# A change to a kernel

A Trainium2 kernel in raw Bass. Each change is traced through the code before it is run; then its result is given, and at the end why.

## The inputs

The reference program's inputs, by name, type and shape:

~~~text
L0_attn_h: float32 [2, 1024, 256]
L0_attn_Wq_c: float32 [256, 64]
L0_attn_Wq_up: float32 [64, 2048]
L0_attn_Wk: float32 [256, 128]
L0_attn_Wv: float32 [256, 128]
L0_attn_W_comp: float32 [4096, 128]
L0_attn_q_norm_w: float32 [128]
L0_attn_k_norm_w: float32 [128]
L0_attn_sink: float32 [16]
L0_attn_Wg: float32 [4, 512, 256]
L0_attn_Wo: float32 [1024, 256]
L0_ffn_weight: float32 [256, 256]
L0_ffn_bias: float32 [256]
~~~

## The kernel

This version passes the check below. Parts that the changes do not touch are left out, as marked.

~~~python
from contextlib import ExitStack
import concourse.bass as bass
import numpy as np
from concourse import mybir
BATCH, SEQ, HID = 2, 1024, 256
HEADS, D, QC = 16, 128, 64
BLK, WIN = 16, 64
ROPE = 64
GROUPS, INTER = 4, 256
CAP = 50.0
P = 128
NT = BATCH * SEQ // P
SPREAD = 2.0 ** 3.5
TPB = SEQ // P
NBLK = SEQ // BLK
PAIRS = HEADS // 2
KC = HID // P
VW = D + 1
SPAN = WIN + SEQ
SCALE = float(D) ** -0.5
TAB = 2 * ROPE
MASKED = -1e30
SUB = 8
CHUNKS = BATCH * TPB
# ... lines 25 to 38 left out
def build(nc, h, wqc, wqup, wk, wv, wcomp, qnw, knw, sink, wg, wo, fw, fb, rope_t, block_t, window_t, out):
    f32, bf16, i32 = mybir.dt.float32, mybir.dt.bfloat16, mybir.dt.int32
    f32r, f16 = mybir.dt.float32r, mybir.dt.float16
    ALU, ACT, AX = mybir.AluOpType, mybir.ActivationFunctionType, mybir.AxisListType
    h_v = h.rearrange("b (j p) c -> p (b j) c", p=P)
    out_v = out.rearrange("b s c -> (b s) c")
    ctx = ExitStack()
    with ctx:
        def sb(name, shape, dt=f32):
            return ctx.enter_context(nc.sbuf_tensor(name, shape, dt))
        def over(name, shape, dt=f32):
            with nc.sbuf_tensor(name, shape, dt) as room:
                return room
        def sem(name):
            return ctx.enter_context(nc.semaphore(name))
        H = sb("H", [P, NT, HID])
        ident = sb("ident", [P, P])
        rope_s = sb("rope_s", [P, TPB, TAB])
        level = sb("level", [P, P], bf16)
        wkv = over("wkv", [P, 2, KC, 2 * D], f32r)
        keep = sb("keep", [P, HEADS, WIN])
        wqup_p = sb("wqup_p", [P, 2, HEADS * D], f32r)
        xcT = sb("xcT", [P, NT * P], f32r)
        kT = sb("kT", [P, 2, BATCH * SPAN], f16)
        V = sb("V", [P, 2 * NT, VW])
        ckTs = sb("ckTs", [P, 2, BATCH * NBLK], f16)
        ckTv = sb("ckTv", [P, 2, BATCH * NBLK], f16)
        hT_low = over("hT_low", [P, KC, BATCH, SEQ], f32r)
        Weff = sb("Weff", [P, 2, HEADS, HID], f16)
        staged = sb("staged", [P, HEADS, HID])
        CW = sb("CW", [P, CHUNKS, HID])
        wqc2 = over("wqc2", [P, 2, KC, 2, QC], f32r)
        wfT = sb("wfT", [P, KC, HID])
        fb_s = sb("fb_s", [P, HID])
        sinkb = sb("sinkb", [P, HEADS])
        e0, e1w, skp, skm = (sb(n, [P, HEADS]) for n in ("e0", "e1w", "skp", "skm"))
        e1 = sb("e1", [P, PAIRS])
        qw, kw, wqk = (sb(n, [P, 1]) for n in ("qw", "kw", "wqk"))
        hT_high = over("hT_high", [P, KC, BATCH, SEQ], f32r)
        room_h, room_comp, room_wg = (sb(n, [P, w]) for n, w in (
            ("room_h", KC * BATCH * SEQ), ("room_comp", BLK * KC * D), ("room_wg", HEADS * INTER)))
        room_wgT = over("room_wgT", [P, KC * HEADS * P])
        cw_rows = nc.dram_tensor("cw_rows", (BATCH * NBLK, HEADS * HID), f32).ap()
        aoT = sb("aoT", [P, 2, 2, PAIRS, P], f16)
        ao16 = sb("ao16", [P, 2, PAIRS, 2, D], f16)
        hT = [hT_high, hT_low]
        hB = staged[:, :, :].rearrange("p h c -> p (h c)").rearrange("p (k m n) -> p k m n", k=KC, m=BLK)
        wcomp_s = room_comp[:, :].rearrange("p (m d) -> p m d", d=D)
        wg_s = room_wg[:, :].rearrange("p (f i) -> p f i", i=INTER)
        wgT = room_wgT[:, :].rearrange("p (k f) -> p k f", k=KC)
        room_wo, room_K = sb("room_wo", [P, GROUPS * KC * HID]), sb("room_K", [P, (NT + 1) * D])
        wo_s = room_wo[:, :].rearrange("p (k n) -> p k n", n=HID)
        K = room_K[:, :].rearrange("p (t d) -> p t d", d=D)
        total, norms = sb("total", [P, 8]), sb("norms", [P, 3])
        half, unit, o_inv = sb("half", [P, 1]), sb("unit", [P, 4]), sb("o_inv", [P, 1])
        v_unit, w_unit, v_inv, w_inv = (unit[:, n:n + 1] for n in range(4))
        ckn, ckw = sb("ckn", [P, 1]), sb("ckw", [P, 1])
        fsum, fscale, fthr, fthn = (sb(n, [P, 1]) for n in ("fsum", "fscale", "fthr", "fthn"))
        def part(room, start, pattern, size=HEADS * D, **axes):
            return room[:, start:start + size].rearrange(pattern, **axes)
        sq = part(room_wg, 0, "p (a d) -> p a d", d=D)
        sqk = part(room_wgT, 0, "p (a d) -> p a d", d=D)
        krt1, krt2 = (part(room_wgT, 2048 + 1024 * n, "p (a d) -> p a d", NT * ROPE, d=ROPE) for n in range(2))
        junk = keep[:, :, :].rearrange("p a q -> p (a q)")
        ck_sq = room_comp[:, 1024:1152]
        sq_first = part(staged[:, :, :].rearrange("p h c -> p (h c)"), 0, "p (a d) -> p a d", d=D)
        rt2 = part(room_comp, 3072, "p (a d) -> p a d", HEADS * ROPE, d=ROPE)
        wqup_s, rest = (CW[:, TPB * n:TPB * (n + 1), :].rearrange("p a n -> p (a n)") for n in range(2))
        fw_s = part(rest, 0, "p (k n) -> p k n", KC * HID, k=KC)
        wkv_s = part(rest, 512, "p (k n) -> p k n", KC * 2 * D, k=KC)
        wqc_s = part(rest, 1024, "p (k n) -> p k n", KC * QC, k=KC)
        ones = rest[:, 1280:1408]
        tables, window = rest[:, 1408:1408 + P + NBLK], rest[:, 1600:1664]
        fw_a, fw_b = (part(room_comp, 512 * n, "p (k n) -> p k n", KC * HID, k=KC) for n in range(2))
        E = part(room_comp, 0, "p (c a q) -> p c a q", c=2, q=WIN)
        Pm = part(room_wg, 0, "p (c a q) -> p c a q", c=2, q=WIN)
        ao = part(room_wg, 2048, "p (c a d) -> p c a d", c=2, d=D)
        qp = part(room_K, 0, "p (h a d) -> p h a d", h=2, d=D // 2).bitcast(f16)
        qT = part(room_h, 0, "p (h a q) -> p h a q", h=2, q=P // 2).bitcast(f16)
        Ec = part(room_h, 3072, "p (n a) -> p n a", HEADS * NBLK, a=HEADS)
        x1T = part(room_h, 2048, "p (k n) -> p k n", KC * P, k=KC)
        x1b = room_h[:, 2304:2560]
        below = room_h[:, 2560:3072].bitcast(bf16).rearrange("p (a n) -> p a n", n=NBLK)
        y, z, x1, res = (room_wo[:, HID * n:HID * (n + 1)] for n in range(4))
        PcT = part(room_wo, 1024, "p (a q) -> p a q", TPB * P, q=P)
        ssk = sb("ssk", [P, NT + 1])
        ssq = sb("ssq", [P, HEADS])
        mn, sc, rc = (room_K[:, 2048 + HEADS * n:2048 + HEADS * (n + 1)] for n in range(3))
        skr, skh = sb("skr", [P, 2, HEADS]), sb("skh", [P, 2, HEADS], bf16)
        dn, r8 = sb("dn", [P, PAIRS]), sb("r8", [P, PAIRS])
        bns, mv = sb("bns", [P, 2, 6]), sb("mv", [P, 2, 2])
        nx, ny, nu, nt = (sb(n, [P, NT + 2]) for n in ("nx", "ny", "nu", "nt"))
        PS = ctx.enter_context(nc.psum_tensor("PS", [P, 8 * 512], f32))
        def bank(b, n=1):
            return PS[:, 512 * b:512 * (b + n)]
        s_h = [sem(f"s_h{g}") for g in range(4)]
        s_tab, s_blk, s_comp, s_wg, s_wo, s_wk, s_wqc, s_wq, s_small = (sem(n) for n in (
            "s_tab", "s_blk", "s_comp", "s_wg", "s_wo", "s_wk", "s_wqc", "s_wq", "s_small"))
        s_id = sem("s_id")
        s_ps = sem("s_ps")
        s_eva, s_evd = sem("s_eva"), sem("s_evd")
        s_hi, s_lo = sem("s_hi"), sem("s_lo")
        s_wh, s_wl = sem("s_wh"), sem("s_wl")
        s_hh, s_hl, s_wp, s_wr = sem("s_hh"), sem("s_hl"), sem("s_wp"), sem("s_wr")
        s_kva, s_kvd, s_hp, s_ss, s_up = sem("s_kva"), sem("s_kvd"), sem("s_hp"), sem("s_ss"), sem("s_up")
        s_sq, s_ks, s_kr, s_kn = (sem(n) for n in (
            "s_sq", "s_ks", "s_kr", "s_kn"))
        s_fs, s_fw = sem("s_fs"), sem("s_fw")
        s_tot, s_unit, s_cks, s_ckn, s_small2, s_win, s_fth = (sem(n) for n in (
            "s_tot", "s_unit", "s_cks", "s_ckn", "s_small2", "s_win", "s_fth"))
        s_sm, s_e, s_keep = sem("s_sm"), sem("s_e"), sem("s_keep")
        s_cwa, s_cwd, s_cww, s_cwr = sem("s_cwa"), sem("s_cwd"), sem("s_cww"), sem("s_cwr")
        s_setp, s_sets, s_setd = sem("s_setp"), sem("s_sets"), sem("s_setd")
        p_q, p_sw, p_cs, p_o, p_pv, p_ct, p_xt, p_f = (sem(n) for n in (
            "p_q", "p_sw", "p_cs", "p_o", "p_pv", "p_ct", "p_xt", "p_f"))
        a_sq, a_tanh, a_es, a_ec, a_qt, a_ct, a_at, a_xt = (sem(n) for n in (
            "a_sq", "a_tanh", "a_es", "a_ec", "a_qt", "a_ct", "a_at", "a_xt"))
        d_nq, d_nl, g_rs = sem("d_nq"), sem("d_nl"), sem("g_rs")
        d_red, d_qn, d_rope, d_add, d_cmax, d_rc, d_ql, d_ao, d_fr, d_y = (sem(n) for n in (
            "d_red", "d_qn", "d_rope", "d_add", "d_cmax", "d_rc", "d_ql", "d_ao", "d_fr", "d_y"))
        g_mask, g_cn, g_al, g_rl, g_x1, g_xb, g_out = (sem(n) for n in (
            "g_mask", "g_cn", "g_al", "g_rl", "g_x1", "g_xb", "g_out"))
        s_out, s_qt, s_ah, s_al = sem("s_out"), sem("s_qt"), sem("s_ah"), sem("s_al")
        s_chain = sem("s_chain")
        def qbank(hf):
            return bank(2 * hf, 2)
        def ffn_bank(mid):
            return bank(7) if mid else bank(6)
        def wait(eng, s, value):
            if value > 0:
                eng.wait_ge(s, value)
        def groups(t):
            return t % TPB + 1
        def scores(t):
            return PS[:, 2048:3072].rearrange("p (b x) -> p b x", b=2)[:, :, 0:8 * SUB * groups(t)].rearrange(
                "p b (a n) -> p b a n", a=8)
        order = [("H", n) for n in range(4)]
        for n in (0, 2, 4, 6):
            order += [("KV", n), ("KV", n + 1)] + [("H", n + 4 + m) for m in range(2) if n < 4]
        G_H, G_KV = ([order.index((name, n)) for n in range(8)] for name in ("H", "KV"))
        NAMES = ("CK", 1), ("XC", 4), ("KT", 4), ("CKT", 1), ("WG", 8), ("SC", 1), ("FS", 1), ("WE", 8), ("CW", 8), ("FT", 1)
        starts = dict(zip((n for n, _ in NAMES), np.cumsum([16] + [c for _, c in NAMES]).tolist()))
        G_CK, G_XC, G_KT, G_CKT, G_WG, G_SC, G_FS, G_WE, G_CW, G_FT = starts.values()
        by_scalar = [g % 2 == 0 or G_WG <= g < G_WG + 8 if g < G_CW else g - G_CW not in (2, 4, 6) for g in range(G_FT + 1)]
        by_scalar[G_CK], by_scalar[G_SC], by_scalar[G_FS] = True, False, True
        def gbank(g):
            return bank(7 if g == G_FT else 4 + (g - G_XC) % 4 if g >= G_XC else g % 8)
        def ours(mine, start, n):
            return [g for g in range(n) if by_scalar[start + g] != bool(mine)]
        def before_in_bank(g):
            return g - 4 if g >= G_KT else g - 5 if g >= G_XC else g - 8
        def two(g):
            return gbank(g).rearrange("p (k n) -> p k n", k=2)
        def by_head(hf):
            return qbank(hf).rearrange("p (a d) -> p a d", d=D)
        def key_parts(g):
            if g == 4:
                return ckTs[:, 0, :], gbank(G_CKT)[:, 0:P], ckTs[:, 1, :]
            at = (g // 2) * SPAN + WIN + (g % 2) * 512
            return kT[:, 0, at:at + 512], gbank(G_KT + g), kT[:, 1, at:at + 512]
        def keys_values(eng, copy, signal, g):
            eng.wait_ge(s_ps, G_KV[g] + 1)
            t, kv = 2 * g, gbank(G_KV[g]).rearrange("p (t x d) -> p x t d", t=2, x=2)
            w = V[:, :, 0:D].rearrange("p (t c) d -> p c t d", c=2)
            n = 1 if (t + 2) % TPB == 0 else 2
            copy(K[:, t:t + 2, :], kv[:, 0, :, :])
            copy(w[:, 1, t:t + 2, :], kv[:, 1, :, :])
            copy(w[64:P, 0, t:t + 2, :], kv[0:64, 1, :, :])
            copy(w[0:64, 0, t + 1:t + 1 + n, :], kv[64:P, 1, 0:n, :]).then_inc(signal, 1)
        def by_block(g):
            return hB[:, :, :, 16 * g:16 * g + 16].rearrange("p k m n -> p k n m")
        def tokens(part, g):
            return hT[part][:, :, g // 4, (g % 4) * 256:(g % 4) * 256 + 256]
        def value_weights(eng, copy, mine):
            for g in ours(mine, G_CW, 8):
                eng.wait_ge(s_ps, G_CW + g + 1)
                copy(staged[:, 2 * g:2 * g + 2, :], two(G_CW + g)).then_inc(s_cwd if mine else s_cwa, 1)
# ... lines 216 to 238 left out
        PARTS = ((0, 0), (1, 0), (0, 1))
        def all_steps(body):
            for i in range(-1, NT + 2):
                body(i, *(0 <= i + 1 - n < NT for n in range(4)))
        block_ctx = ctx.enter_context(nc.Block())
        @block_ctx.sync
        def _(sp):
# ... lines 246 to 257 left out
            sp.dma_start(window, window_t).then_inc(s_win, 16)
            sp.dma_start(fw_s[:, :, :], fw.rearrange("(k p) n -> p k n", p=P)).then_inc(s_small2, 16)
            sp.dma_start(fb_s[:, :], fb.partition_broadcast(P)).then_inc(s_small2, 16)
            def queries(t):
                wait(sp, p_cs, t)
                for n, hf, ready in ((0, 0, a_qt), (0, 1, a_qt), (1, 0, d_ql), (1, 1, d_ql)):
                    heads = slice(8 * hf, 8 * hf + 8)
                    sp.wait_ge(ready, 2 * t + hf + 1)
                    sp.dma_start(qT[:, n, heads, :], qp[:, n, heads, :].rearrange("p a d -> p (a d)"),
                                 transpose=True).then_inc(s_qt, 16)
            def outputs(i):
                wait(sp, p_o, i)
                for n, ready in ((0, a_at), (1, g_al)):
                    sp.wait_ge(ready, 2 * i + 2)
                    for r in range(2):
                        sp.dma_start(aoT[:, n, r, :, :].rearrange("p a (c q) -> p (a c) q", q=WIN),
                                     ao16[r * WIN:(r + 1) * WIN, n, :, :, :].rearrange("p a c d -> p (a c d)"),
                                     transpose=True).then_inc(s_ah if n == 0 else s_al, 16)
            for i in range(-1, NT + 2):
# ... lines 277 to 287 left out
                if i >= 2:
                    sp.wait_ge(g_out, i - 1)
                    sp.dma_start(out_v[(i - 2) * P:(i - 1) * P, :], res[:, :]).then_inc(s_out, 16)
            sp.wait_ge(s_out, 16 * NT + 16)
        @block_ctx.tensor
        def _(pe):
            made = [0]
            def begin(g):
                assert g == made[0]
                copied(pe, before_in_bank(g))
                return gbank(g)
            def end(ins):
                ins.then_inc(s_ps, 1)
                made[0] += 1
# ... lines 302 to 304 left out
            def tokens_T(g):
                pe.wait_ge(s_h[g // 2], 16)
                b = begin(G_H[g])
                for k in range(KC):
                    for t in range(2):
                        last = nc.tensor.transpose(b[:, (2 * k + t) * P:(2 * k + t + 1) * P],
                                                   H[:, 2 * g + t, k * P:(k + 1) * P], ident[:, :])
                end(last)
            def keys_values_of(g):
                b = begin(G_KV[g])
                pe.wait_ge(s_hl, g + 1)
                for t in (2 * g, 2 * g + 1):
                    at = (t % TPB) * P
                    for k in range(KC):
                        for n, (hp, wp) in enumerate(PARTS):
                            last = nc.tensor.matmul(b[:, (t % 2) * 2 * D:(t % 2 + 1) * 2 * D], hT[hp][:, k, t // TPB, at:at + P],
                                                    wkv[:, wp, k, :], start=k == n == 0, stop=k == KC - 1 and n == 2)
                end(last)
# ... lines 323 to 347 left out
            def queries(t):
                for hf in range(2):
                    wait(pe, d_ql, 2 * t + hf - 1)
                    if hf:
                        wait(pe, a_ct, t - 1)
                    for n in (2 * hf, 2 * hf + 1):
                        for w in range(2):
                            last = nc.tensor.matmul(qbank(hf)[:, (n % 2) * 512:(n % 2 + 1) * 512], xcT[:, t * P:(t + 1) * P],
                                                    wqup_p[:, w, n * 512:(n + 1) * 512], start=w == 0, stop=w == 1)
                    last.then_inc(p_q, 1)
# ... lines 358 to 372 left out
            for g in range(8):
                b = begin(G_WG + g)
                for k in range(KC):
                    for f in range(2):
                        last = nc.tensor.transpose(b[:, (2 * k + f) * P:(2 * k + f + 1) * P],
                                                   wg_s[:, 2 * g + f, k * P:(k + 1) * P], ident[:, :])
                end(last)
            pe.wait_ge(s_tot, 8)
            b = begin(G_SC)
            end(nc.tensor.matmul(b[:, 0:8], ones[:, :], total[:, :], start=True, stop=True))
            pe.wait_ge(s_fs, 1)
            b = begin(G_FS)
            end(nc.tensor.matmul(b[:, 0:1], ones[:, :], fsum[:, :], start=True, stop=True))
            def output_weights():
                pe.wait_ge(s_wo, 16)
                for g in range(8):
                    copied(pe, G_WG + g)
                    b = begin(G_WE + g)
                    for f in range(2):
                        hd = 2 * g + f
                        for k in range(KC):
                            last = nc.tensor.matmul(b[:, f * HID:(f + 1) * HID], wgT[:, k, hd * P:(hd + 1) * P],
                                                    wo_s[:, (hd // GROUPS) * KC + k, :], start=k == 0, stop=k == KC - 1)
                    end(last)
            def ffn_weights():
                pe.wait_ge(s_fw, 1)
                b = begin(G_FT)
                for k in range(KC):
                    for o in range(KC):
                        last = nc.tensor.transpose(b[:, (2 * k + o) * P:(2 * k + o + 1) * P],
                                                   wfT[:, o, k * P:(k + 1) * P], ident[:, :])
                end(last)
            def value_weights():
                pe.wait_ge(s_setd, 1)
                for g in range(8):
                    copied(pe, G_WE + g)
                    b = begin(G_CW + g)
                    for f in range(2):
                        for n, (kp, wp) in enumerate(PARTS):
                            last = nc.tensor.matmul(b[:, f * HID:(f + 1) * HID], ckTv[:, kp, :], Weff[:, wp, 2 * g + f, :],
                                                    start=n == 0, stop=n == 2)
                    end(last)
            def step(i, front, mid, proj, ffn):
                if front:
                    t = i + 1
                    if t:
                        queries(t)
                if ffn:
                    pe.wait_ge(g_x1, i - 1)
                    wait(pe, d_fr, i - 2)
                    if not mid:
                        pe.wait_ge(d_ao, 2 * NT)
                    for k in range(KC):
                        last = nc.tensor.transpose(ffn_bank(mid)[:, HID + k * P:HID + (k + 1) * P],
                                                   x1[:, k * P:(k + 1) * P], ident[:, :])
                    last.then_inc(p_xt, 1)
                def feed_forward():
                    pe.wait_ge(a_xt, i - 1)
                    for k in range(KC):
                        last = nc.tensor.matmul(ffn_bank(mid)[:, HID:2 * HID], x1T[:, k, :], wfT[:, k, :],
                                                start=k == 0, stop=k == KC - 1)
                    last.then_inc(p_f, 1)
                if ffn and not mid:
                    feed_forward()
                if i == 0:
                    pe.wait_ge(s_lo, 9)
                    copied(pe, G_CW + 6)
                    copied(pe, G_CW + 7)
                    pe.wait_ge(s_sets, 1)
                    pe.wait_ge(s_setd, 2)
                if mid:
                    pe.wait_ge(s_qt, 64 * i + 64)
                    at = i * P + (i // TPB) * WIN
                    for u, b in enumerate((6, 4, 5, 6)):
                        wait(pe, *((a_tanh, 4 * i + 1) if u == 3 else (d_ao, 2 * i)))
                        c, hf = divmod(u, 2)
                        for n, (kp, qp) in enumerate(PARTS):
                            last = nc.tensor.matmul(bank(b), kT[:, kp, at + c * WIN:at + c * WIN + P],
                                                    qT[:, qp, 8 * hf:8 * hf + 8, c * WIN:(c + 1) * WIN],
                                                    start=n == 0, stop=n == 2)
                        last.then_inc(p_sw, 1)
                        if ffn and u == 1:
                            feed_forward()
                    first, n = (i // TPB) * NBLK, SUB * groups(i)
                    for hf in range(2):
                        pe.wait_ge(a_tanh, 4 * i + 2 + hf)
                        nc.tensor.matmul(bank(4 + hf)[:, 0:8 * n], level[:, :], below[:, 8 * hf:8 * hf + 8, NBLK - n:],
                                         start=True, stop=True)
                        for hd in range(8):
                            for kp, qp in PARTS:
                                last = nc.tensor.matmul(bank(4 + hf)[:, hd * n:hd * n + n - 1],
                                                        qT[:, qp, 8 * hf + hd, :], ckTs[:, kp, first:first + n - 1],
                                                        start=False, stop=True, skip_group_check=True)
# ... lines 466 to 471 left out
                def project_blocks(start, chunks):
                    if 0 in chunks:
                        pe.wait_ge(a_ct, t + 1)
                        if t == 0:
                            pe.wait_ge(s_cwr, 16)
                    end, last = groups(t) - 1, None
                    for g in chunks:
                        rows = P - HEADS if g == end else P
                        last = nc.tensor.matmul(o, PcT[0:rows, g, :], CW[0:rows, TPB * (t // TPB) + g, :],
                                                start=start and g == 0, stop=not start and g == end)
                    return last
                if proj:
                    t = i - 1
                    if i == 1:
                        copied(pe, G_FT)
                    wait(pe, d_y, t)
                    if ffn and mid:
                        pe.wait_ge(d_fr, t)
                    if not mid:
                        project_blocks(True, range(groups(t)))
                    pe.wait_ge(s_ah, 32 * t + 32)
                def project_high():
                    for hd in range(HEADS):
                        for wp in range(2):
                            last = nc.tensor.matmul(o, aoT[:, 0, hd % 2, hd // 2, :], Weff[:, wp, hd, :],
                                                    start=mid and hd == wp == 0, stop=False)
                    return last
                def project_low():
                    pe.wait_ge(s_al, 32 * t + 32)
                    for hd in range(HEADS):
                        last = nc.tensor.matmul(o, aoT[:, 1, hd % 2, hd // 2, :], Weff[:, 0, hd, :],
                                                start=False, stop=not mid and hd == HEADS - 1)
                    return last
# ... lines 505 to 509 left out
                def values(c):
# ... lines 511 to 513 left out
                    else:
                        pe.wait_ge(d_ao, 2 * i + 1)
                    for pr in (3, 4, 5, 0, 1, 2, 6, 7):
                        if c == 0 and pr in (0, 6):
# ... lines 518 to 531 left out
                def probs_T(n):
                    chunks = range(4 * n, min(4 * n + 4, groups(i)))
                    for g in chunks:
                        last = nc.tensor.transpose(bank(2 + n)[:, (g % 4) * P:(g % 4 + 1) * P],
                                                   Ec[:, SUB * g:SUB * (g + 1), :], ident[:, :])
                    if groups(i) - 1 in chunks:
                        last.then_inc(p_ct, 1)
                if mid:
                    pe.wait_ge(g_cn, i + 1)
                    if front:
                        pe.wait_ge(d_ql, 2 * i + 4)
                    probs_T(0)
                    probs_T(1)
            all_steps(step)
        @block_ctx.scalar
        def _(act):
            for n, w in enumerate((wk, wv)):
                act.dma_start(wkv_s[:, :, n * D:(n + 1) * D], w.rearrange("(k p) n -> p k n", p=P)).then_inc(s_wk, 16)
            act.dma_start(wqc_s[:, :, :], wqc.rearrange("(k p) n -> p k n", p=P)).then_inc(s_wqc, 16)
            def narrow(dst, src, s):
                nc.scalar.activation(dst, src, ACT.Copy).then_inc(s, 1)
            def evac(g, dst, src, scale=1.0):
                act.wait_ge(s_ps, g + 1)
                nc.scalar.mul(dst, src, scale).then_inc(s_eva, 1)
# ... lines 556 to 568 left out
            def squares(n, data):
                wait(act, s_tot, n)
                nc.scalar.activation(junk.rearrange("p (a d) -> p a d", d=data.shape[2]), data, ACT.Square,
                                     accum_out=total[:, n:n + 1]).then_inc(s_tot, 1)
            def latent(g):
                act.wait_ge(s_ps, G_XC + g + 1)
                nc.scalar.activation(xcT[0:QC, g * 512:(g + 1) * 512], gbank(G_XC + g)[0:QC, :],
                                     ACT.Copy).then_inc(s_hi, 1)
# ... lines 577 to 603 left out
            for g in range(8):
                evac(G_WG + g, wgT[:, :, 2 * g * P:2 * g * P + 256], two(G_WG + g))
            evac(G_FS, fscale[:, :], gbank(G_FS)[:, 0:1], 1.0 / (HID * HID))
            def square(t, hf):
                act.wait_ge(p_q, 2 * t + hf + 1)
                wait(act, d_red, 2 * t)
                wait(act, p_pv, 2 * t - 3 + hf)
                nc.scalar.activation((sq if t else sq_first)[:, 8 * hf:8 * hf + 8, :], by_head(hf), ACT.Square).then_inc(a_sq, 1)
            def query_high(t, hf):
                act.wait_ge(d_qn, 2 * t + hf + 1)
                wait(act, s_qt, 64 * t - 48 + 16 * hf)
                narrow(qp[:, 0, 8 * hf:8 * hf + 8, :], by_head(hf), a_qt)
            def output_weights():
                act.wait_ge(s_unit, 1)
                for g in range(8):
                    act.wait_ge(s_ps, G_WE + g + 1)
                    nc.scalar.mul(Weff[:, 0, 2 * g:2 * g + 2, :], two(G_WE + g), w_unit).then_inc(s_wh, 1)
                    if g in (4, 5):
                        act.wait_ge(s_ps, G_CKT + 1)
                        query_high(0, g - 4)
            def step(i, front, mid, proj, ffn):
                if front and i < 1:
                    square(i + 1, 0)
                if ffn:
                    act.wait_ge(p_xt, i - 1)
                    narrow(x1T[:, :, :], ffn_bank(mid)[:, HID:2 * HID].rearrange("p (k n) -> p k n", k=KC), a_xt)
                if front:
                    square(i + 1, 1)
                if i == -1:
                    output_weights()
                if i == 0:
                    act.wait_ge(s_fw, 1)
                if mid:
                    for u, b in enumerate((6, 4, 5, 6)):
                        c, hf = divmod(u, 2)
                        if hf == 0:
                            wait(act, g_mask, 2 * i + c - 1)
                        act.wait_ge(p_sw, 4 * i + u + 1)
                        nc.scalar.activation(E[:, c, 8 * hf:8 * hf + 8, :], bank(b).rearrange("p (a q) -> p a q", q=WIN),
                                             ACT.Tanh, scale=1.0 / CAP).then_inc(a_tanh, 1)
                    for c in range(2):
                        act.wait_ge(a_tanh, 4 * i + 2 * c + 2)
                        nc.scalar.activation(E[:, c, :, :], E[:, c, :, :], ACT.Exp, scale=CAP).then_inc(a_es, 1)
                if mid:
                    if i == 0:
                        evac(G_FT, wfT[:, :, :], two(G_FT))
                    act.wait_ge(d_cmax, i + 1)
                    wait(act, p_ct, i)
                    n = SUB * groups(i)
                    for hd in range(HEADS):
                        last = nc.scalar.activation(Ec[:, 0:n, hd], bank(4 + hd // 8)[:, (hd % 8) * n:(hd % 8 + 1) * n], ACT.Exp,
                                                    bias=mn[:, hd:hd + 1], accum_out=sc[:, hd:hd + 1])
                        if hd % 8 == 7:
                            last.then_inc(a_ec, 1)
                if front and i >= 0:
                    query_high(i + 1, 0)
                    query_high(i + 1, 1)
                if i == -1:
                    value_weights(act, lambda dst, src: nc.scalar.mul(dst, src, v_unit), 0)
                if mid:
                    def output_high(c):
                        act.wait_ge(d_ao, 2 * i + c + 1)
                        wait(act, s_ah, 32 * i)
                        narrow(ao16[:, 0, :, c, :], ao[:, c, :, :], a_at)
                    output_high(0)
                    act.wait_ge(p_ct, i + 1)
                    n = groups(i)
                    narrow(PcT[:, 0:n, :], bank(2, 2)[:, 0:n * P].rearrange("p (a q) -> p a q", q=P), a_ct)
                    if i + 2 < NT:
                        square(i + 2, 0)
                    output_high(1)
            all_steps(step)
        @block_ctx.vector
        def _(dve):
            V_ = nc.vector
            since = [0]
            def link(ins):
                ins.then_inc(s_chain, 1)
                since[0] += 1
                dve.wait_ge(s_chain, since[0])
            def after_link():
                dve.wait_ge(s_chain, since[0])
            def chained(ins):
                ins.then_inc(s_chain, 1)
                since[0] += 1
# ... lines 689 to 708 left out
            def rsqrt(*rooms):
                for n in range(10):
                    rsqrt_part(n, *rooms)
                after_link()
            def evac(g, dst, src, scale=None):
                dve.wait_ge(s_ps, g + 1)
                if scale is None:
                    V_.tensor_copy(dst, src).then_inc(s_evd, 1)
                else:
                    V_.tensor_scalar(dst, src, scale, None, ALU.mult).then_inc(s_evd, 1)
# ... lines 719 to 723 left out
            dve.wait_ge(s_wp, 1)
            V_.tensor_tensor(wkv[:, 1, :, :], wkv_s[:, :, :], wkv[:, 0, :, :].bitcast(f32), ALU.subtract).then_inc(s_wr, 1)
            dve.wait_ge(s_wp, 2)
            V_.tensor_tensor(wqc2[:, 1, :, :, :], wqc_s.unsqueeze(2).to_broadcast([P, KC, 2, QC]), wqc2[:, 0, :, :, :].bitcast(f32),
                             ALU.subtract).then_inc(s_wr, 1)
            for name, g in order:
                if name == "H":
                    dve.wait_ge(s_hh, g + 1)
                    V_.tensor_tensor(tokens(1, g), two(G_H[g]), tokens(0, g).bitcast(f32), ALU.subtract).then_inc(s_hl, 1)
                elif g % 2:
                    keys_values(dve, V_.tensor_copy, s_kvd, g)
            dve.wait_ge(s_small, 48)
            V_.scalar_tensor_tensor(wqk[:, :], qw[:, :], SPREAD ** -0.5, kw[:, :], ALU.mult, ALU.mult).then_inc(s_sm, 1)
            link(V_.tensor_scalar(skm[:, :], sinkb[:, :], 0.0, None, ALU.max))
            V_.tensor_tensor(skp[:, :], sinkb[:, :], skm[:, :], ALU.subtract).then_inc(s_sm, 1)
            copied(dve, G_KV[6])
            dve.wait_ge(s_tab, 16)
# ... lines 741 to 743 left out
            dve.wait_ge(s_sq, 1)
            V_.tensor_reduce(ssk[:, 0:NT], sqk, AX.X, ALU.add).then_inc(s_ss, 1)
            dve.wait_ge(s_ss, 1)
            link(V_.tensor_scalar(nx[:, 0:NT], ssk[:, 0:NT], 1.0 / D, 1e-6, ALU.mult, ALU.add))
# ... lines 748 to 750 left out
            def latent_low(g):
                dve.wait_ge(s_hi, g + 1)
                V_.tensor_tensor(xcT[QC:P, g * 512:(g + 1) * 512], gbank(G_XC + g)[0:QC, :],
                                 xcT[0:QC, g * 512:(g + 1) * 512].bitcast(f32), ALU.subtract).then_inc(s_lo, 1)
            latent_low(0)
            copied(dve, G_CK)
            link(V_.tensor_tensor(ck_sq, K[:, NT, :], K[:, NT, :], ALU.mult))
            link(V_.tensor_reduce(ssk[:, NT:], ck_sq, AX.X, ALU.add))
            V_.tensor_scalar(ckw[:, :], ssk[:, NT:], 1.0 / D, 1e-6, ALU.mult, ALU.add).then_inc(s_cks, 1)
            V_.tensor_tensor(K[:, 0:NT, :], K[:, 0:NT, :], ny[:, 0:NT].unsqueeze(2).to_broadcast([P, NT, D]),
                             ALU.mult).then_inc(s_kn, 1)
# ... lines 762 to 765 left out
            for g in range(4):
                dve.wait_ge(s_hi, 5 + g)
                hi, src, lo = key_parts(g)
                V_.scalar_tensor_tensor(lo, src, wqk[:, 0:1], hi, ALU.mult, ALU.subtract).then_inc(s_lo, 1)
            dve.wait_ge(s_ps, G_CKT + 1)
            hi, src, lo = key_parts(4)
            link(V_.tensor_scalar(ckTv[:, 0, :], src, kw[:, 0:1], None, ALU.mult))
            V_.scalar_tensor_tensor(ckTv[:, 1, :], src, kw[:, 0:1], ckTv[:, 0, :], ALU.mult, ALU.subtract).then_inc(s_setd, 1)
            dve.wait_ge(s_hi, 9)
            V_.scalar_tensor_tensor(lo, src, wqk[:, 0:1], hi, ALU.mult, ALU.subtract).then_inc(s_lo, 1)
            dve.wait_ge(s_small2, 32)
            V_.tensor_reduce(fsum[:, :], fw_s[:, :, :], AX.XY, ALU.add, apply_absolute_value=True).then_inc(s_fs, 1)
            dve.wait_ge(s_sets, 2)
            left = sinkb
# ... lines 780 to 809 left out
            V_.memset(nu[:, :], -0.5).then_inc(s_setd, 1)
            link(V_.memset(nx[:, :], 1.0))
            def weights_rest(*groups):
                for g in groups:
                    dve.wait_ge(s_wh, g + 1)
                    V_.scalar_tensor_tensor(Weff[:, 1, 2 * g:2 * g + 2, :], two(G_WE + g), w_unit,
                                            Weff[:, 0, 2 * g:2 * g + 2, :], ALU.mult, ALU.subtract).then_inc(s_wl, 1)
            NORM1, NORM2 = HEADS, HEADS + 1
            def step(i, front, mid, proj, ffn):
                first = i == -1
                t = i + 1
                if front:
                    for hf in range(2):
                        dve.wait_ge(a_sq, 2 * t + hf + 1)
                        V_.tensor_reduce(ssq[:, 8 * hf:8 * hf + 8], (sq if t else sq_first)[:, 8 * hf:8 * hf + 8, :], AX.X, ALU.add).then_inc(d_red, 1)
                    dve.wait_ge(d_red, 2 * t + 2)
                    V_.tensor_scalar(nx[:, 0:HEADS], ssq[:, :], SPREAD / D, SPREAD * 1e-6, ALU.mult, ALU.add).then_inc(d_nq, 1)
                if ffn:
                    dve.wait_ge(p_f, i - 1)
                    dve.wait_ge(g_xb, i - 1)
                    wait(dve, g_out, i - 2)
                    V_.tensor_tensor(z[:, :], ffn_bank(mid)[:, HID:2 * HID], x1b, ALU.add).then_inc(d_fr, 1)
                    dve.wait_ge(d_fr, i - 1)
                    chained(V_.bn_stats(bns[:, 1, :], z[:, :]))
                tab = rope_s[:, t % TPB:t % TPB + 1, :]
                def rope_products(hf):
                    heads = slice(8 * hf, 8 * hf + 8)
                    q_rope = by_head(hf)[:, :, 0:ROPE]
                    V_.tensor_tensor(rt2[:, heads, :], q_rope, tab[:, :, ROPE:].to_broadcast([P, 8, ROPE]), ALU.mult)
                    V_.tensor_tensor(q_rope, q_rope, tab[:, :, 0:ROPE].to_broadcast([P, 8, ROPE]), ALU.mult).then_inc(d_rope, 1)
                if front:
                    rope_products(0)
                if first:
                    weights_rest(0)
                if mid:
                    dve.wait_ge(p_cs, i + 1)
                    wait(dve, a_ec, 2 * i)
                    V_.tensor_reduce(mn[:, :].rearrange("p (b a) -> p b a", b=2), scores(i), AX.X, ALU.max,
                                     negate=True).then_inc(d_cmax, 1)
                if front:
                    rope_products(1)
                if first:
                    weights_rest(1)
                if front:
                    for hf in range(2):
                        heads = slice(8 * hf, 8 * hf + 8)
                        dve.wait_ge(d_rope, 2 * t + hf + 1)
                        for half in range(2):
                            dst, src = (slice(32 * x, 32 * x + 32) for x in (half, 1 - half))
                            last = V_.tensor_tensor(by_head(hf)[:, :, dst], by_head(hf)[:, :, dst], rt2[:, heads, src], ALU.add)
                        last.then_inc(d_add, 1)
                if first:
                    weights_rest(2)
                if front:
                    dve.wait_ge(g_rs, t + 1)
                    for hf in range(2):
                        heads = slice(8 * hf, 8 * hf + 8)
                        dve.wait_ge(d_add, 2 * t + hf + 1)
                        V_.tensor_tensor(by_head(hf), by_head(hf),
                                         ny[:, heads].unsqueeze(2).to_broadcast([P, 8, D]), ALU.mult).then_inc(d_qn, 1)
                if first:
                    weights_rest(3, 4)
                def divide(c):
# ... lines 873 to 875 left out
                    def split(x):
                        return x[:, 0:6].rearrange("p (k n) -> p k n", k=2), x[:, 6:8]
                    for pv, d, e in zip((full[:, :, :, D], third[:, :, D]), split(dn), split(e1)):
                        chained(V_.tensor_tensor(d, pv, e, ALU.add))
                    if c == 0:
                        dve.wait_ge(a_ec, 2 * i + 2)
                        wait(dve, g_cn, i)
                        V_.reciprocal(rc[:, :], sc[:, :]).then_inc(d_rc, 1)
                    after_link()
                    link(V_.reciprocal(r8[:, :], dn[:, :]))
                    wait(dve, g_al, 2 * i + c - 1)
                    for o, pv, r in ((ao[:, c, 0:6, :].rearrange("p (k n) d -> p k n d", k=2), full[:, :, :, 0:D],
                                      split(r8)[0].unsqueeze(3).to_broadcast([P, 2, 3, D])),
                                     (ao[:, c, 6:8, :], third[:, :, 0:D], split(r8)[1].unsqueeze(2).to_broadcast([P, 2, D]))):
                        last = V_.tensor_tensor(o, pv, r, ALU.mult)
                    last.then_inc(d_ao, 1)
                    dve.wait_ge(d_ao, 2 * i + c + 1)
                def query_rest(hf):
                    heads = slice(8 * hf, 8 * hf + 8)
                    dve.wait_ge(a_qt, 2 * i + 3 + hf)
                    wait(dve, s_qt, 64 * i + 48 + 16 * hf)
                    V_.tensor_tensor(qp[:, 1, heads, :], by_head(hf), qp[:, 0, heads, :], ALU.subtract).then_inc(d_ql, 1)
                if mid:
                    divide(0)
# ... lines 900 to 906 left out
                if proj:
                    dve.wait_ge(p_o, i)
                    wait(dve, g_x1, i - 1)
                    V_.scalar_tensor_tensor(y[:, :], bank(7)[:, 0:HID], o_inv[:, 0:1], H[:, i - 1, :], ALU.mult,
                                            ALU.add).then_inc(d_y, 1)
                    dve.wait_ge(d_y, i)
                    chained(V_.bn_stats(bns[:, 0, :], y[:, :]))
                if proj or ffn:
# ... lines 915 to 919 left out
                    V_.tensor_scalar(nx[:, HEADS + sets.start:HEADS + sets.stop], mv[:, sets, 1], 1e-5, None,
                                     ALU.add).then_inc(d_nl, 1)
                if i == -1:
                    value_weights(dve, lambda dst, src: V_.tensor_scalar(dst, src, v_unit, None, ALU.mult), 1)
# ... lines 924 to 927 left out
        def _(pool):
            G = nc.gpsimd
            G.memset(ident[:, :], 0.0).then_inc(s_setp, 1)
            for bt in range(BATCH):
                last = G.memset(kT[:, :, bt * SPAN:bt * SPAN + WIN], 0.0)
            last.then_inc(s_setp, 1)
            pool.wait_ge(s_setp, 2)
            G.affine_select(out=ident[:, :], in_=ident[:, :], compare_op=ALU.not_equal, fill=1.0,
                            base=0, pattern=[[-1, P]], channel_multiplier=1).then_inc(s_id, 1)
            for g in range(8):
                pool.wait_ge(s_hl, g + 1)
                G.tensor_tensor(by_block(g), *(tokens(n, g).bitcast(f32).rearrange("p k (n m) -> p k n m", m=BLK) for n in range(2)),
                                ALU.add).then_inc(s_hp, 1)
            G.memset(half[:, :], -0.5).then_inc(s_setp, 1)
            for g in range(6, 8):
# ... lines 943 to 945 left out
                t = slice(bt * TPB, bt * TPB + TPB)
                G.tensor_tensor(krt2[:, t, 0:32], K[:, t, 32:64], rope_s[:, :, 96:128], ALU.mult)
                last = G.tensor_tensor(krt2[:, t, 32:64], K[:, t, 0:32], rope_s[:, :, 64:96], ALU.mult)
            last.then_inc(s_kr, 1)
            pool.wait_ge(s_up, 1)
            G.tensor_tensor(wqup_p[:, 1, :], wqup_s[:, :], wqup_p[:, 0, :].bitcast(f32), ALU.subtract).then_inc(s_up, 1)
            pool.wait_ge(s_cks, 1)
            pool.wait_ge(s_setp, 3)
            G.tensor_tensor(ckn[:, :], ckw[:, :], half[:, :], ALU.pow).then_inc(s_ckn, 1)
            pool.wait_ge(s_tot, 8)
            pool.wait_ge(s_win, 16)
            pool.wait_ge(s_e, 1)
            G.tensor_tensor(keep[:, :, :], window.unsqueeze(1).to_broadcast([P, HEADS, WIN]),
                            e0[:, :].unsqueeze(2).to_broadcast([P, HEADS, WIN]), ALU.mult).then_inc(s_keep, 1)
            copied(pool, G_FS)
            G.tensor_scalar(fthr[:, :], fscale[:, :], 1e-10, 0.5, ALU.add, ALU.mult).then_inc(s_fth, 1)
            pool.wait_ge(s_fth, 1)
            G.tensor_scalar(fthn[:, :], fthr[:, :], -1.0, None, ALU.mult).then_inc(s_fth, 1)
            G.tensor_scalar(fw_a[:, :, :], fw_s[:, :, :], fthr[:, 0:1], fscale[:, 0:1], ALU.is_gt, ALU.mult)
            pool.wait_ge(s_fth, 2)
            G.tensor_scalar(fw_b[:, :, :], fw_s[:, :, :], fthn[:, 0:1], fscale[:, 0:1], ALU.is_lt, ALU.mult).then_inc(s_fth, 1)
            pool.wait_ge(s_fth, 3)
            G.tensor_tensor(wfT[:, :, :], fw_a[:, :, :], fw_b[:, :, :], ALU.subtract).then_inc(s_fw, 1)
            def step(i, front, mid, proj, ffn):
                t = i + 1
                def output_low(c):
                    pool.wait_ge(a_at, 2 * i + c + 1)
                    wait(pool, s_al, 32 * i)
                    G.tensor_tensor(ao16[:, 1, :, c, :], ao[:, c, :, :], ao16[:, 0, :, c, :], ALU.subtract).then_inc(g_al, 1)
                def mask(c):
                    if i == c == 0:
                        pool.wait_ge(s_keep, 1)
                    pool.wait_ge(a_es, 2 * i + c + 1)
                    if c == 0 and front:
                        pool.wait_ge(d_red, 2 * t + 2)
                    wait(pool, p_pv, 2 * i + c - 1)
                    G.tensor_tensor(Pm[:, c, :, :], E[:, c, :, :], keep[:, :, :], ALU.mult).then_inc(g_mask, 1)
                if i == -1:
                    pool.wait_ge(s_setd, 2)
                if front:
                    pool.wait_ge(d_nq, t + 1)
                    G.tensor_tensor(ny[:, 0:HEADS], nx[:, 0:HEADS], nu[:, 0:HEADS], ALU.pow).then_inc(g_rs, 1)
                if mid:
                    mask(0)
                if mid:
                    mask(1)
                    pool.wait_ge(d_rc, i + 1)
                    wait(pool, p_ct, i)
                    n = SUB * groups(i) - 1
                    G.tensor_tensor(Ec[:, 0:n, :], Ec[:, 0:n, :], rc[:, :].unsqueeze(1).to_broadcast([P, n, HEADS]),
                                    ALU.mult).then_inc(g_cn, 1)
                    output_low(0)
                if proj or ffn:
                    both = slice(HEADS if proj else HEADS + 1, HEADS + 2 if ffn else HEADS + 1)
                    pool.wait_ge(d_nl, i)
                    G.tensor_tensor(ny[:, both], nx[:, both], nu[:, both], ALU.pow).then_inc(g_rl, 1)
                    pool.wait_ge(g_rl, i)
                if proj:
                    wait(pool, p_xt, i - 1)
                    G.tensor_scalar(x1[:, :], y[:, :], mv[:, 0, 0:1], ny[:, HEADS:HEADS + 1], ALU.subtract,
                                    ALU.mult).then_inc(g_x1, 1)
                    pool.wait_ge(g_x1, i)
                    wait(pool, d_fr, i - 1)
                    G.tensor_tensor(x1b, x1[:, :], fb_s[:, :], ALU.add).then_inc(g_xb, 1)
                if mid:
                    output_low(1)
                if ffn:
                    pool.wait_ge(s_out, 16 * i - 16)
                    G.tensor_scalar(res[:, :], z[:, :], mv[:, 1, 0:1], ny[:, HEADS + 1:HEADS + 2], ALU.subtract,
                                    ALU.mult).then_inc(g_out, 1)
            all_steps(step)
_INS = ["L0_attn_h", "L0_attn_Wq_c", "L0_attn_Wq_up", "L0_attn_Wk", "L0_attn_Wv", "L0_attn_W_comp",
        "L0_attn_q_norm_w", "L0_attn_k_norm_w", "L0_attn_sink", "L0_attn_Wg", "L0_attn_Wo",
        "L0_ffn_weight", "L0_ffn_bias"]
def kernel(**inputs):
# ... lines 1021 to 1028 left out
    args = [nc.dram_tensor(n, a.shape, _mybir.dt.from_np(a.dtype), kind="ExternalInput").ap()
            for n, a in arrays.items()]
    out = nc.dram_tensor("out", (BATCH, SEQ, HID), _mybir.dt.float32, kind="ExternalOutput").ap()
# ... lines 1032 to 1034 left out
~~~

## The check

Each version is built for the chip and then run in the instruction-level simulator with its race detector on. The run must end, and the outputs must be finite and agree with the reference within bounds. A version can fail by a data race, a semaphore race, a deadlock, NaN or inf, wrong values, a read of memory that it has not written, or a refusal by the build. The simulator fills memory that was never written with NaN and refuses most reads of bytes that still belong to an earlier tile. The race detector takes semaphore waits and drains, with what follows from them, as order. Queue order serves between TensorE's matmuls and transposes, except in the row-tile case below; on another engine it does not order a compute instruction's write after an earlier compute instruction's read, whatever the distance. It also counts as data races, when nothing orders them, two engines on one PSUM bank and 32-partition quadrant, reads included; two matmuls from different row tiles of one tiling mode into one bank and quadrant; and two Pool instructions in which different Q7 cores both read or both write the same 16 partitions, the cores being counted from each operand's start partition. A wait on an engine's compute instruction covers its earlier compute instructions. Most reads of SBUF or PSUM bytes last written under another tensor's name are refused, padding included.

## Change 1, to the kernel above

~~~diff
--- before.py
+++ after.py
@@ -68,7 +68,7 @@
         staged = sb("staged", [P, HEADS, HID])
         CW = sb("CW", [P, CHUNKS, HID])
         wqc2 = over("wqc2", [P, 2, KC, 2, QC], f32r)
-        wfT = sb("wfT", [P, KC, HID])
+        wfT = sb("wfT", [P, KC, HID], f16)
         fb_s = sb("fb_s", [P, HID])
         sinkb = sb("sinkb", [P, HEADS])
         e0, e1w, skp, skm = (sb(n, [P, HEADS]) for n in ("e0", "e1w", "skp", "skm"))
@@ -116,7 +116,8 @@
         qp = part(room_K, 0, "p (h a d) -> p h a d", h=2, d=D // 2).bitcast(f16)
         qT = part(room_h, 0, "p (h a q) -> p h a q", h=2, q=P // 2).bitcast(f16)
         Ec = part(room_h, 3072, "p (n a) -> p n a", HEADS * NBLK, a=HEADS)
-        x1T = part(room_h, 2048, "p (k n) -> p k n", KC * P, k=KC)
+        x1T = part(room_h, 2048, "p (x k n) -> p x k n", KC * P, x=2, k=KC).bitcast(f16)
+        ternary = part(room_h, 3584, "p (k n) -> p k n", KC * HID, k=KC)
         x1b = room_h[:, 2304:2560]
         below = room_h[:, 2560:3072].bitcast(bf16).rearrange("p (a n) -> p a n", n=NBLK)
         y, z, x1, res = (room_wo[:, HID * n:HID * (n + 1)] for n in range(4))
@@ -154,8 +155,8 @@
         a_sq, a_tanh, a_es, a_ec, a_qt, a_ct, a_at, a_xt = (sem(n) for n in (
             "a_sq", "a_tanh", "a_es", "a_ec", "a_qt", "a_ct", "a_at", "a_xt"))
         d_nq, d_nl, g_rs = sem("d_nq"), sem("d_nl"), sem("g_rs")
-        d_red, d_qn, d_rope, d_add, d_cmax, d_rc, d_ql, d_ao, d_fr, d_y = (sem(n) for n in (
-            "d_red", "d_qn", "d_rope", "d_add", "d_cmax", "d_rc", "d_ql", "d_ao", "d_fr", "d_y"))
+        d_red, d_qn, d_rope, d_add, d_cmax, d_rc, d_ql, d_ao, d_fr, d_y, d_xl = (sem(n) for n in (
+            "d_red", "d_qn", "d_rope", "d_add", "d_cmax", "d_rc", "d_ql", "d_ao", "d_fr", "d_y", "d_xl"))
         g_mask, g_cn, g_al, g_rl, g_x1, g_xb, g_out = (sem(n) for n in (
             "g_mask", "g_cn", "g_al", "g_rl", "g_x1", "g_xb", "g_out"))
         s_out, s_qt, s_ah, s_al = sem("s_out"), sem("s_qt"), sem("s_ah"), sem("s_al")
@@ -400,7 +401,7 @@
                 for k in range(KC):
                     for o in range(KC):
                         last = nc.tensor.transpose(b[:, (2 * k + o) * P:(2 * k + o + 1) * P],
-                                                   wfT[:, o, k * P:(k + 1) * P], ident[:, :])
+                                                   ternary[:, o, k * P:(k + 1) * P], ident[:, :])
                 end(last)
             def value_weights():
                 pe.wait_ge(s_setd, 1)
@@ -427,10 +428,11 @@
                                                    x1[:, k * P:(k + 1) * P], ident[:, :])
                     last.then_inc(p_xt, 1)
                 def feed_forward():
-                    pe.wait_ge(a_xt, i - 1)
+                    pe.wait_ge(d_xl, i - 1)
                     for k in range(KC):
-                        last = nc.tensor.matmul(ffn_bank(mid)[:, HID:2 * HID], x1T[:, k, :], wfT[:, k, :],
-                                                start=k == 0, stop=k == KC - 1)
+                        for n in range(2):
+                            last = nc.tensor.matmul(ffn_bank(mid)[:, HID:2 * HID], x1T[:, n, k, :], wfT[:, k, :],
+                                                    start=k == n == 0, stop=k == KC - 1 and n == 1)
                     last.then_inc(p_f, 1)
                 if ffn and not mid:
                     feed_forward()
@@ -626,7 +628,7 @@
                     square(i + 1, 0)
                 if ffn:
                     act.wait_ge(p_xt, i - 1)
-                    narrow(x1T[:, :, :], ffn_bank(mid)[:, HID:2 * HID].rearrange("p (k n) -> p k n", k=KC), a_xt)
+                    narrow(x1T[:, 0, :, :], ffn_bank(mid)[:, HID:2 * HID].rearrange("p (k n) -> p k n", k=KC), a_xt)
                 if front:
                     square(i + 1, 1)
                 if i == -1:
@@ -825,12 +827,9 @@
                     dve.wait_ge(d_red, 2 * t + 2)
                     V_.tensor_scalar(nx[:, 0:HEADS], ssq[:, :], SPREAD / D, SPREAD * 1e-6, ALU.mult, ALU.add).then_inc(d_nq, 1)
                 if ffn:
-                    dve.wait_ge(p_f, i - 1)
-                    dve.wait_ge(g_xb, i - 1)
-                    wait(dve, g_out, i - 2)
-                    V_.tensor_tensor(z[:, :], ffn_bank(mid)[:, HID:2 * HID], x1b, ALU.add).then_inc(d_fr, 1)
-                    dve.wait_ge(d_fr, i - 1)
-                    chained(V_.bn_stats(bns[:, 1, :], z[:, :]))
+                    dve.wait_ge(a_xt, i - 1)
+                    V_.tensor_tensor(x1T[:, 1, :, :], ffn_bank(mid)[:, HID:2 * HID].rearrange("p (k n) -> p k n", k=KC),
+                                     x1T[:, 0, :, :], ALU.subtract).then_inc(d_xl, 1)
                 tab = rope_s[:, t % TPB:t % TPB + 1, :]
                 def rope_products(hf):
                     heads = slice(8 * hf, 8 * hf + 8)
@@ -839,6 +838,14 @@
                     V_.tensor_tensor(q_rope, q_rope, tab[:, :, 0:ROPE].to_broadcast([P, 8, ROPE]), ALU.mult).then_inc(d_rope, 1)
                 if front:
                     rope_products(0)
+                if ffn:
+                    dve.wait_ge(p_f, i - 1)
+                    dve.wait_ge(g_xb, i - 1)
+                    wait(dve, g_out, i - 2)
+                    V_.scalar_tensor_tensor(z[:, :], ffn_bank(mid)[:, HID:2 * HID], fscale[:, 0:1], x1b, ALU.mult,
+                                            ALU.add).then_inc(d_fr, 1)
+                    dve.wait_ge(d_fr, i - 1)
+                    chained(V_.bn_stats(bns[:, 1, :], z[:, :]))
                 if first:
                     weights_rest(0)
                 if mid:
@@ -961,11 +968,11 @@
             G.tensor_scalar(fthr[:, :], fscale[:, :], 1e-10, 0.5, ALU.add, ALU.mult).then_inc(s_fth, 1)
             pool.wait_ge(s_fth, 1)
             G.tensor_scalar(fthn[:, :], fthr[:, :], -1.0, None, ALU.mult).then_inc(s_fth, 1)
-            G.tensor_scalar(fw_a[:, :, :], fw_s[:, :, :], fthr[:, 0:1], fscale[:, 0:1], ALU.is_gt, ALU.mult)
+            G.tensor_scalar(fw_a[:, :, :], fw_s[:, :, :], fthr[:, 0:1], 1.0, ALU.is_gt, ALU.mult)
             pool.wait_ge(s_fth, 2)
-            G.tensor_scalar(fw_b[:, :, :], fw_s[:, :, :], fthn[:, 0:1], fscale[:, 0:1], ALU.is_lt, ALU.mult).then_inc(s_fth, 1)
+            G.tensor_scalar(fw_b[:, :, :], fw_s[:, :, :], fthn[:, 0:1], 1.0, ALU.is_lt, ALU.mult).then_inc(s_fth, 1)
             pool.wait_ge(s_fth, 3)
-            G.tensor_tensor(wfT[:, :, :], fw_a[:, :, :], fw_b[:, :, :], ALU.subtract).then_inc(s_fw, 1)
+            G.tensor_tensor(ternary[:, :, :], fw_a[:, :, :], fw_b[:, :, :], ALU.subtract).then_inc(s_fw, 1)
             def step(i, front, mid, proj, ffn):
                 t = i + 1
                 def output_low(c):
~~~

### Trace

1. Hunks in order.
 - `wfT` becomes f16, 1,024 bytes per partition instead of 2,048.
 - `x1T` becomes `[P, 2, KC, 128]` f16 in `room_h` 2048..2304. `ternary` is f32 at `room_h` 3584..4096.
 - Semaphore `d_xl` is added.
 - G_FT transposes read `ternary`.
 - `feed_forward` waits on `d_xl` and runs 4 f16 matmuls.
 - ACT narrows into `x1T[:, 0]`.
 - DVE writes `x1T[:, 1]`. The `z` block moves after `rope_products(0)` and multiplies by `fscale`.
 - Pool writes 0/1 masks into `fw_a` and `fw_b`, and their difference into `ternary` instead of `wfT`.

2. Shapes of `x1T`. 256 f32 split as x=2, k=2, n=64; the bitcast gives n=128 f16. It ends at 2304, where `x1b` begins. `x1T[:, n, k, :]` is `[P, 128]` f16 and `wfT[:, k, :]` is `[P, 256]` f16, so both matmul operands are f16. The output is 256 fp32 columns, inside one bank. The flags are start at k=n=0 and stop at k=1, n=1: one group of four.

3. Values. The old weight was (mask difference)·`fscale`, and now `z` is PSUM·`fscale` + `x1b`, which is the same product. ±1 and 0 are exact in f16, and high plus low f16 parts keep about 22 bits of `x1`. The values agree.

4. Does `d_xl` count correctly? The first ffn trip is i=2: DVE waits `a_xt` ≥ 1 and raises `d_xl` to 1; PE waits for i-1 = 1. At i=9 both are 8. At the last, i=17, both are 16. It matches.

5. Can the moved wait deadlock? At i=2 PE runs `queries(3)`, the transposes (`p_xt`), and window scores u=0,1 that wait `d_ao` 4 and `s_qt` 192, all from earlier steps. ACT narrows after `p_xt`, before `square(3, 1)`. DVE then raises `d_xl`, PE raises `p_f`, and DVE reads. At i=16 and 17 `feed_forward` follows the transposes directly and needs only ACT and DVE. No cycle appears.

6. Is `x1T` overwritten too early? ACT's write at i waits `p_xt` ≥ i-1. Those transposes follow the previous `feed_forward` on PE, which had waited `d_xl`, so both the PE and DVE reads of the old tile are covered. DVE's write waits `a_xt`, which carries the same order.

7. PSUM. In mid steps the tile is `bank(7)[:, 256:512]`. ACT reads after `p_xt`, DVE after `a_xt`, PE writes after `d_xl`, DVE reads after `p_f`, and the projection into bank 7 waits `pe.wait_ge(d_fr, t)`. The subtract has one PSUM input and f16 SBUF output, which is legal. The `z` operation has one PSUM tensor, one SBUF tensor and a `[P, 1]` scalar, also legal.

8. `fscale` on DVE: ACT writes it, Pool waits `copied(pool, G_FS)`, and DVE waits `g_xb`. That chain orders the read.

9. `ternary` covers bytes of `hT_high`. Pool writes after the G_FS copy, which follows the PE's G_FS matmul; `begin` asserts group order, so XC and KV reads precede it. `Ec` reaches 3584 only when n exceeds 32, at i=4, while `evac(G_FT, ...)` waits for the transposes at i=0. The printed lines close this.

10. Mixed scalars in Pool's `tensor_scalar`: pointer `fthr` and immediate 1.0. The Trainium skill, on DVE scalar operands, says an immediate is fp32 whatever the other scalar's dtype; this poses no dtype conflict. No refusal is shown by the printed lines.

11. Does shrinking `wfT` disturb the overlay before it? `over` allocates and frees at once, so the next `sb` starts at the same address. `wqc2` is `[P, 2, KC, 2, QC]` f32r: 2·2·2·64·4 = 2,048 bytes. Old `wfT` was 2·256·4 = 2,048 bytes, an exact cover. Other overlays match too: `wkv` 4,096 bytes against `keep` 16·64·4 = 4,096; `hT_low` 16,384 against `Weff` 2·16·256·2 = 16,384.

12. New `wfT` is 2·256·2 = 1,024 bytes. It covers only `wqc2[:, 0]`. The next allocation is `fb_s = sb("fb_s", [P, HID])`, 1,024 bytes, which now sits exactly on `wqc2[:, 1]`.

13. Who touches those bytes? DVE writes them: `V_.tensor_tensor(wqc2[:, 1, :, :, :], ...).then_inc(s_wr, 1)`. The XC matmuls need that low part on PE (their lines are left out). SP writes `fb_s` with `sp.dma_start(fb_s[:, :], fb.partition_broadcast(P)).then_inc(s_small2, 16)`, among the setup loads.

14. Does anything order that DMA after the DVE write and the PE reads? The printed lines directly before it are the `window` and `fw_s` loads, with no wait. Sync lines 246 to 257 are left out, but `fb_s` used to have private bytes and needed no wait. Its `s_small2` wait on DVE (`dve.wait_ge(s_small2, 32)`) comes long after the `wqc2` write and orders only what follows it. So the DMA and the DVE write are unordered as far as the lines show.

15. Consequences if it runs on: a DMA landing first is overwritten by the `wqc2` low part, and Pool's `x1b` add later reads `fb_s` bytes last written under `wqc2`. A DMA landing between the DVE write and the XC matmuls corrupts the latent weights. Both come later than the unordered pair of writes.

16. Forecast: the handshake, `ternary` and arithmetic close. The fault is `fb_s` moved onto live `wqc2[:, 1]`. A data race between the SP load and DVE or PE accesses should be met first; a refused read under another name is the secondary outcome. Only an unprinted late wait on SP would remove it.

Verdict before the run: it fails with a data race (chance of passing: 6 in 100).

### Result

The version failed with a data race.

~~~text
RaceCondition: Single-core race (core 0)
WRITE(wqc2) without proper synchronization with prior op WRITE(fb_s) that updates s_small2 to 32, but this WRITE only waited on s_small2 >= 0. The prior op is SDMA packets on HWDGE queue of SP (qSPDynamicHW) engines 0,1,2,3,4,5,6,7,8,9,10,11,12,13,14,15 (#16 on engine 0).
Prior Instruction I-68 :  SP DMACopy out=[dt.float32@fb_s_set:[[256, 128], [1, 256]]] in=[dt.float32@in_L0_ffn_bias_set:[[0, 128], [1, 256]]] queue=qSPDynamicHW mode=Copy oob_is_err=True cce_op=AluOpType.bypass single_packet=False ant_dge_precooked=True  update:S[s_small2]+=16
Current Instruction I-4626 : DVE TensorTensor wait:S[s_wp]>=2 out=[dt.float32r@wqc2_set+256:[[512, 128], [1, 256]]] in=[dt.float32@CW_set+3072:[[4096, 128], [64, 2], [0, 2], [1, 64]], dt.float32@wqc2_set:[[512, 128], [1, 256]]] op=AluOpType.subtract  update:S[s_wr]++1
~~~

## Trying a fix

Steps 12 to 14 found this: I-68 is the SP load of `fb_s`, 256 elements; I-4626 is the DVE subtraction into `wqc2` from element 256 of 512, waiting only on `s_wp`. The f16 `wfT` must keep its former 2,048-byte footprint; reserving 1,024 bytes behind it restores every later offset.

~~~diff
--- before.py
+++ after.py
@@ -70,4 +70,5 @@
         wqc2 = over("wqc2", [P, 2, KC, 2, QC], f32r)
         wfT = sb("wfT", [P, KC, HID], f16)
+        sb("wfT_room", [P, HID])
         fb_s = sb("fb_s", [P, HID])
         sinkb = sb("sinkb", [P, HEADS])
~~~

The unused 1,024 bytes cover `wqc2[:, 1]`, so `fb_s` and all later tensors return to their former addresses, and the space total equals that of the passing kernel. No wait or count changes. The remaining risk is a second fault behind the first, in the reuse of `room_h` by `ternary`, the `d_xl` handshake or the moved `z` block; their printed waits appear to close. Chance of passing: 91 in 100.

The patched version passed the check.

The run confirms that the extra 1,024 bytes cure the fault; the patched version was not run on a chip. It adds no order and gives up the space that the f16 `wfT` saved. "must keep its former 2,048-byte footprint" is too strong: `wfT` itself now has 1,024 bytes, and any layout would serve that puts no tensor on `wqc2[:, 1]` whose accesses are not ordered after the last use of `wqc2`. Moving `fb_s` alone would not do, since `sinkb` and the small tensors behind it would slide there instead. The printed code shows no other shrunken cover. No run tested the `d_xl` or `ternary` hunks alone.

## Why change 1 failed

The rule comes from the check's description: a DMA's write and an engine's write of the same bytes need an order by semaphore waits or drains, or by what follows from them. Before the change no such order was needed here, because the f32 `wfT` filled the whole freed space and `fb_s` had bytes of its own past it.

A chip would be exposed too (not run): the Trainium skill's DMA page makes the completion semaphore the ordering an author has. If the load lands first, the subtract leaves weight residue where the `x1b` add expects the bias.

The trace in hindsight. The forecast was right, by the right cause. Steps 11 and 12 decided it and hold, as the recounted sizes show; step 13 named both writers. Step 14 rested partly on left-out Sync lines; the message settles that no order reached the DVE write. Step 13 took the PE reads of the low part from left-out lines, and the message names only the two writes. The second outcome, a refused read under another name, was not reached; the patched version lacks the overlap. Its pass also agrees with steps 3 to 10 on the handshake, the values and `ternary`.

To carry over. When a tensor that lies over a freed overlay changes its size, by dtype or shape, recount the bytes against the overlay. Check which later tensors slide onto it and whether their first writes are ordered after the overlay's last use.
